# A change to a kernel

A Trainium2 kernel in raw Bass. Each change is traced through the code before it is run; then its result is given, and at the end why.

## The inputs

The reference program's inputs, by name, type and shape:

~~~text
x: float32 [3125, 256]
src: int32 [50000]
dst: int32 [50000]
edge_weight: float32 [50000]
L0_gnn_weight1: float32 [64, 256]
L0_gnn_weight2: float32 [64, 256]
L0_gnn_gamma: float32 [256]
L0_gnn_beta: float32 [256]
L0_ffn_W_gat: float32 [256, 16]
L0_ffn_att_src: float32 [4, 4]
L0_ffn_att_dst: float32 [4, 4]
L0_ffn_b_gat: float32 [16]
L0_ffn_ln_gamma: float32 [16]
L0_ffn_ln_beta: float32 [16]
L0_ffn_W1: float32 [4, 256, 512]
L0_ffn_b1: float32 [4, 512]
L0_ffn_W2: float32 [4, 512, 256]
L0_ffn_b2: float32 [4, 256]
L0_ffn_edge_index: int32 [2, 32768]
L1_gnn_W_qkv: float32 [256, 768]
L1_gnn_b_qkv: float32 [768]
L1_gnn_W_out: float32 [256, 256]
L1_gnn_b_out: float32 [256]
L1_ffn_gate_w: float32 [256, 16]
L1_ffn_gate_b: float32 [16]
L1_ffn_w1: float32 [16, 256, 512]
L1_ffn_b1: float32 [16, 512]
L1_ffn_w2: float32 [16, 512, 256]
L1_ffn_b2: float32 [16, 256]
L1_ffn_gamma: float32 [256]
L1_ffn_beta: float32 [256]
~~~

## The kernel

This version passes the check below. Parts that the changes do not touch are left out, as marked.

~~~python
from contextlib import ExitStack
import concourse.bass as bass
from concourse import mybir
F32 = mybir.dt.float32
BF16 = mybir.dt.bfloat16
I32 = mybir.dt.int32
ALU = mybir.AluOpType
ACT = mybir.ActivationFunctionType
AX = mybir.AxisListType.X
P = 128
N = 3125
D = 256
NT = -(-N // P)
NP = NT * P
TAIL_ROWS = N - (NT - 1) * P
GT = 5
NG = NT // GT
# ... lines 18 to 20 left out
NH = 32
E1 = 50000
J1 = 14
NJ1 = 392
NB1 = NJ1 // J1
FULL1 = E1 // NJ1
REST1 = E1 - FULL1 * NJ1
E2 = 32768
J2 = 16
# ... lines 30 to 36 stand in the diff
        self.eng, self.sem, self.base, self.n, self.start = eng, sem, 0, 0, 0
    def inc(self, ins):
        ins.then_inc(self.sem, 1)
        self.n += 1
    def wait(self):
        if not (isinstance(self.base, int) and self.base + self.n == 0):
            self.eng.wait_ge(self.sem, self.base + self.n)
    def seq(self, ins):
        self.inc(ins)
        self.wait()
    def at(self, i, per):
        if isinstance(i, int) and i == 0:
            self.start = self.base + self.n
        self.base, self.n, self.per = self.start + i * per, 0, per
    def end(self, trips):
        assert self.n == self.per, f"passes count {self.n}, said {self.per}"
        self.base, self.n = self.start + trips * self.per, 0
def loop(eng, trips, body):
    body(0)
    if trips > 1:
        with eng.Fori(1, trips) as i:
            body(i)
def zero(i):
    return isinstance(i, int) and i == 0
def row(tile, t):
    return tile[:, bass.ds(t, 1), :].rearrange("p a d -> p (a d)")
def table_rows(tab):
    return tab.rearrange("(t p) f -> p t f", p=P)
def kernel_body(nc, x, src, dst, edge_weight, g0_w1, g0_w2, g0_gamma, g0_beta, f0_wgat,
# ... lines 66 to 68 left out
    top = ExitStack()
    v, a = nc.vector, nc.scalar
    count = [0]
    def dram(name, shape, dt=F32):
        return nc.dram_tensor(name, shape, dt, kind="Internal").ap()
    def phase():
        ctx = ExitStack()
# ... lines 76 to 82 left out
        def sb(name, shape, dt=F32):
            return ctx.enter_context(nc.sbuf_tensor(name + tag, shape, dt))
        def ps(name, shape, dt=F32):
            return ctx.enter_context(nc.psum_tensor(name + tag, shape, dt))
        def sem(name):
            own_sems.append(nc.alloc_semaphore(name=name + tag))
            return own_sems[-1]
        return ctx, sb, ps, sem
    def keep_sb(ctx, name, shape, dt=F32):
        return ctx.enter_context(nc.sbuf_tensor(name, shape, dt))
    ticks = {}
    def hold(eng, sem, value):
        if isinstance(value, int):
            eng.wait_ge(sem, value)
        else:
            name = str(eng.engine)
            if name not in ticks:
                ticks[name] = top.enter_context(nc.semaphore("tick_" + name.split(".")[-1]))
# ... lines 101 to 106 stand in the diff
        iota_free = keep_sb(top, "iota_free", [P, P])
        iota_part = keep_sb(top, "iota_part", [P, 1])
# ... lines 109 to 131 stand in the diff
        by_dst_tab = dram("by_dst_tab", [P * NJ2, 2], I32)
        key_tab = [dram("key_tab0", [P * NJ1]), dram("key_tab1", [P * NJ2])]
# ... lines 134 to 138 left out
        def start_phase():
            ctx, sb, ps, sem = phase()
            with ctx:
                ii = sb("ii", [P, P], I32)
                ip = sb("ip", [P, 1], I32)
                iotas, made, cleared, x_in = sem("iotas"), sem("made"), sem("cleared"), sem("x_in")
                with nc.Block() as block:
                    @block.gpsimd
                    def _(pool):
                        nc.gpsimd.iota(ii[:, :], pattern=[[1, P]], base=0, channel_multiplier=0).then_inc(iotas, 1)
                        nc.gpsimd.iota(ip[:, :], pattern=[[0, 1]], base=0, channel_multiplier=1).then_inc(iotas, 1)
                    @block.sync
                    def _(sp):
                        sp.dma_start(X[:, 0:NT - 1, :], table_rows(x[0:(NT - 1) * P, :])).then_inc(x_in, 16)
                        sp.wait_ge(cleared, 1)
                        sp.dma_start(X[0:TAIL_ROWS, NT - 1, :], x[(NT - 1) * P:N, :]).then_inc(x_in, 16)
                        sp.wait_ge(x_in, 32)
# ... lines 156 to 166 left out
        def norm_phase(table=None, rows_keep=None, cols_keep=None, project=None):
# ... lines 168 to 174 left out
                stored, copied, group_free = sem("stored"), sem("copied"), sem("group_free")
                if turn:
                    turned, columns = sem("turned"), sem("columns")
# ... lines 178 to 334 left out
                psI, psT = ps("psI", [P, 512]), ps("psTot", [P, 512])
                tot, scan, t1 = sb("tot", [P, NH]), sb("scan", [P, NH]), sb("t1", [P, NH])
                summed, chain = sem("summed"), sem("chain")
                with nc.Block() as block:
                    @block.tensor
                    def _(pe):
                        nc.tensor.matmul(psI[:, 0:NH], upper[:, :], counts[:, :], start=True, stop=True)
                        nc.tensor.matmul(psT[:, 0:NH], ones[:, :], counts[:, :], start=True, stop=True).then_inc(summed, 1)
# ... lines 343 to 370 left out
                    def _(sp):
                        sp.wait_ge(cleared, 1)
                        for tile, dr in ((src1, src), (dst1, dst)):
                            sp.dma_start(tile[0:FULL1, :], dr[0:FULL1 * NJ1].rearrange("(p j) -> p j", j=NJ1)).then_inc(e_in, 16)
                            sp.dma_start(tile[FULL1:FULL1 + 1, 0:REST1], dr[FULL1 * NJ1:E1].unsqueeze(0)).then_inc(e_in, 16)
                        sp.dma_start(nexti[0:FULL1, :], dst.rearrange("(e o) -> e o", o=1)[NJ1:(FULL1 * NJ1 + 1):NJ1, :], allow_slow_non_contiguous=True).then_inc(e_in, 16)
# ... lines 377 to 489 left out
                        psH, psL = ps("psH", [P, 2, 512]), ps("psL", [P, 2, 512])
# ... lines 491 to 623 left out
        def reload_phase(table, NJ, fields, keep, pen, cont):
            ctx, sb, ps, sem = phase()
            with ctx:
                W = table.shape[1]
                rows_in = sb("rows_in", [P, NJ, W], I32)
# ... lines 629 to 631 left out
                with nc.Block() as block:
                    @block.sync
                    def _(sp):
                        grid = table.rearrange("(p j) w -> p j w", j=NJ)
                        sp.dma_start(rows_in[:, :, :], grid).then_inc(r_in, 16)
                        sp.wait_ge(cleared, 1)
                        sp.dma_start(nexti[0:P - 1, :], grid[1:P, 0, 0:1], allow_slow_non_contiguous=True).then_inc(r_in, 16)
                    @block.vector
                    def _(dve):
                        c = Count(dve, chain)
                        c.seq(v.memset(nexti[:, :], -2))
                        dve.sem_inc(cleared, 1)
# ... lines 644 to 649 left out
                        c.wait()
                        run_flags(dve, c, keyf, nextf, NJ, keep, penx, cont, tmp)
# ... lines 652 to 683 stand in the diff
                    @block.vector
                    def _(dve):
                        c = Count(dve, chain)
# ... lines 687 to 698 stand in the diff
                                for j in range(J1):
                                    hold(dve, scaled, b * J1 + j + 1)
                                    prev = carry[:, :] if j == 0 else G[:, s, j - 1, :]
# ... lines 702 to 721 stand in the diff
            with ctx:
                own = sb("own", [P, NT, D])
                HW = NP // 8
# ... lines 725 to 731 left out
                psA, psT = ps("psA", [P, 2, 512]), ps("psT", [P, 2, 512])
                ps1 = ps("ps1", [P, 2, 512])
                h_in, own_in, chain, signed = sem("h_in"), sem("own_in"), sem("chain"), sem("signed")
                hots, tailed, added, turned, columns = sem("hots"), sem("tailed"), sem("added"), sem("turned"), sem("columns")
# ... lines 736 to 751 left out
                    def _(pool):
                        for t in range(NT):
                            pool.indirect_dma_start(out=own[:, t, :], out_offset=None, in_=sum_tab,
                                                    in_offset=bass.IndirectOffsetOnAxis(ap=end0[:, t:t + 1], axis=0)).then_inc(own_in, 16)
# ... lines 756 to 857 left out
        def merge_phase(H, F, tails, cont, endrow, table, agg, self_score=None, self_rows=None, eps=None):
            W, C = 2 * H + F, F // H
# ... lines 860 to 877 left out
                    def _(sp):
                        sp.wait_ge(z_ready, 1)
                        sp.dma_start(table[table.shape[0] - 1:table.shape[0], :], zrow[:, :]).then_inc(z_stored, 16)
                    @block.gpsimd
                    def _(pool):
                        pool.wait_ge(z_stored, 16)
                        for t in range(NT):
                            pool.indirect_dma_start(out=own[:, t, :], out_offset=None, in_=table,
                                                    in_offset=bass.IndirectOffsetOnAxis(ap=endrow[:, t:t + 1], axis=0)).then_inc(own_in, 16)
# ... lines 887 to 989 left out
        def gat_phase(HG, self_score, agg):
            H, F, W = 4, 16, 24
# ... lines 992 to 1015 left out
            with ctx:
                hs, hd = sb("hs", [P, 2, J2, W]), sb("hd", [P, 2, J2, W])
                iS = sb("iS", [P, 2, 2, J2], I32)
                feat, score = sb("feat", [P, F, NJ2]), sb("score", [P, H, NJ2])
                M, AE = sb("M", [P, H, NJ2 + 1]), sb("AE", [P, 2, H, NJ2])
                ST = sb("ST", [P, NJ2, W])
                got = [sem("got0"), sem("got1")]
                staged, spread, args, exps, states, stored, chain = (sem(n) for n in ("staged", "spread", "args", "exps", "states", "stored", "chain"))
# ... lines 1024 to 1071 left out
                    def _(act):
                        act.wait_ge(args, 1)
                        flat = AE[:, :, :, :].rearrange("p n h j -> p (n h j)")
                        a.activation(flat, flat, ACT.Exp).then_inc(exps, 1)
                    @block.sync
                    def _(sp):
                        sp.wait_ge(states, 1)
                        sp.dma_start(gat_tab[0:E2, :].rearrange("(p j) w -> p j w", j=NJ2), ST[:, :, :]).then_inc(stored, 16)
                        sp.wait_ge(stored, 16)
                merge_phase(H, F, ST[:, NJ2 - 1, :], cont2, end2, gat_tab, agg, self_score[:, :, :], HG, 1e-16)
        def router_phase(agg, SC):
            F = 16
            ctx, sb, ps, sem = phase()
            with ctx:
# ... lines 1086 to 1088 left out
                with nc.Block() as block:
                    @block.sync
                    def _(sp):
                        for n, dr in enumerate((f0_bgat, f0_lng, f0_lnb)):
                            sp.dma_start(prm[:, n, :], dr.partition_broadcast(P)).then_inc(prm_in, 16)
                    @block.vector
                    def _(dve):
# ... lines 1096 to 1106 left out
                        dve.sem_inc(vars_, 1)
# ... lines 1108 to 1112 left out
                        c.seq(v.tensor_reduce(SC[:, :, :], A.rearrange("p t (h e) -> p t e h", h=4), AX, ALU.add))
                        c.seq(v.tensor_scalar(SC[:, :, :], SC[:, :, :], 0.25, None, ALU.mult))
                    @block.scalar
# ... lines 1116 to 1127 stand in the diff
                    def _(dve):
                        c = Count(dve, chain)
                        over = lambda t: t.unsqueeze(2).broadcast_to([P, NT, E])
                        numbers = iota_free[:, 0:E].unsqueeze(1).broadcast_to([P, NT, E])
                        for n in range(2):
# ... lines 1133 to 1136 left out
                            c.seq(v.tensor_tensor(mask[n][:, :, :], t1[:, :, :], over(first[:, :]), ALU.is_equal))
                            if n == 0:
# ... lines 1139 to 1144 stand in the diff
                        c.seq(v.tensor_tensor(w[:, 1, :], w[:, 0, :], e2[:, :], ALU.mult))
                        for n in range(2):
                            c.seq(v.tensor_tensor(mask[n][:, :, :], mask[n][:, :, :], over(w[:, n, :]), ALU.mult))
                        c.seq(v.tensor_tensor(G[:, :, :].rearrange("p e t -> p t e"), mask[0][:, :, :], mask[1][:, :, :], ALU.add))
                    @block.scalar
# ... lines 1150 to 1174 stand in the diff
                        nc.tensor.transpose(psA[:, 0, 0:E * FC], b1r[:, :], ident[0:E * FC, 0:E * FC]).then_inc(b1_turned, 1)
                        pe.wait_ge(chain, 1)
                        def body(g):
                            for s in range(GT):
# ... lines 1179 to 1181 left out
                                nc.tensor.transpose(psG[0:E, s % 2, 0:P], gS[:, s, :], ident[:, :]).then_inc(turned, 1)
# ... lines 1183 to 1198 left out
                    def _(dve):
                        dve.wait_ge(b1_turned, 1)
                        v.tensor_copy(b1T[:, :], psA[:, 0, 0:E * FC]).then_inc(chain, 1)
                        dve.wait_ge(chain, 1)
                        def body(g):
                            if not zero(g):
                                hold(dve, turned, g * GT)
                            v.tensor_copy(gS[:, :, :], G[:, :, bass.ds(g * GT, GT)].rearrange("p e t -> p t e")).then_inc(gs, 1)
                            for s in range(GT):
# ... lines 1208 to 1219 stand in the diff
                with nc.Block() as block:
                    @block.sync
                    def _(sp):
                        def body(i):
                            for s in range(2):
                                if not zero(i):
                                    hold(sp, rows_out, NT * (2 * i + s - 1))
                                sp.dma_start(W1s[:, s, :, :], w1[bass.ds(2 * i + s, 1), :, :].rearrange("a (k p) f -> p (a k) f", p=P)).then_inc(w_in[s], 16)
                                sp.dma_start(W2s[:, s, :, :], w2[bass.ds(2 * i + s, 1), :, :].rearrange("a (c p) d -> p (a c) d", p=P)).then_inc(w_in[s], 16)
# ... lines 1229 to 1270 left out
                    def _(act):
                        def body(i, last):
                            for n in range(IT):
# ... lines 1274 to 1276 left out
                                for f in range(FC):
                                    hold(act, hidden, (i * IT + n) * FC + f + 1)
                                    a.activation(hT[:, n % 2, f, :].rearrange("p (a c) -> p a c", a=2), psH4[f % 2][:, :, 0:HN], func,
                                                 bias=b1T[:, bass.ds((2 * i + s) * FC + f, 1)]).then_inc(acted, 1)
                        passes(act, body)
                    @block.vector
                    def _(dve):
                        def body(i, last):
                            for n in range(IT):
                                s, g = n // NG, n % NG
                                for t in range(GT):
                                    hold(dve, rows_out, (i * IT + n) * GT + t + 1)
                                    o = acc[:, g * GT + t, :]
# ... lines 1290 to 1295 stand in the diff
            SCALE = DH ** -0.5
            ctx, sb, ps, sem = phase()
            with ctx:
                Q, KV = sb("Q", [P, 2, J1, D]), sb("KV", [P, 2, J1, 2 * D])
                iS = sb("iS", [P, 2, 2, J1], I32)
                S, pen, M = sb("S", [P, 2, H, J1 + 1]), sb("pen", [P, 2, H, J1 + 1]), sb("M", [P, 2, H, J1 + 1])
                AE, L = sb("AE", [P, 2, 2, H, J1 + 1]), sb("L", [P, 2, H, J1 + 1])
                ST = sb("ST", [P, 2, J1, W])
                tmp = sb("tmp", [P, 2, D])
                got, stored = [sem("got0"), sem("got1")], [sem("stored0"), sem("stored1")]
                staged, read, args, exps, states, chain = (sem(n) for n in ("staged", "read", "args", "exps", "states", "chain"))
# ... lines 1307 to 1388 left out
        def out_phase(agg, XNR):
            H, DH = 8, 32
# ... lines 1391 to 1398 left out
                    def _(sp):
                        sp.dma_start(wo[:, :, :], g1_wout.rearrange("(k p) n -> p k n", p=P)).then_inc(w_in, 16)
                        sp.dma_start(bo[:, :], g1_bout.partition_broadcast(P)).then_inc(w_in, 16)
# ... lines 1402 to 1447 left out
        def last_norm_phase(Y):
            ctx, sb, ps, sem = phase()
            with ctx:
# ... lines 1451 to 1453 left out
                with nc.Block() as block:
                    @block.sync
                    def _(sp):
                        sp.dma_start(gam[:, :], f1_gamma.partition_broadcast(P)).then_inc(p_in, 16)
                        sp.dma_start(bet[:, :], f1_beta.partition_broadcast(P)).then_inc(p_in, 16)
# ... lines 1459 to 1479 left out
                    def _(act):
                        act.wait_ge(stats, 1)
                        a.activation(sd[:, :], mv[:, :, 1], ACT.Sqrt, bias=eps_col[:, :]).then_inc(rooted, 1)
        def finish_phase(tile):
            ctx, sb, ps, sem = phase()
            with ctx:
                out_stored = sem("out_stored")
                with nc.Block() as block:
                    @block.sync
                    def _(sp):
                        sp.dma_start(table_rows(out[0:(NT - 1) * P, :]), tile[:, 0:NT - 1, :]).then_inc(out_stored, 16)
# ... lines 1491 to 1497 stand in the diff
            gnn0_phase()
        if LAST_PHASE >= 2:
            f_ctx = ExitStack()
# ... lines 1501 to 1506 stand in the diff
                with r_ctx:
                    HG = keep_sb(r_ctx, "HG", [P, NT, 24])
                    agg0 = keep_sb(r_ctx, "agg0", [P, NT, 16])
                    self_score = keep_sb(r_ctx, "self_score", [P, NT, 4])
                    SC0 = keep_sb(r_ctx, "SC0", [P, NT, 4])
                    norm_phase(cols_keep=XNT0, project=(f0_wgat, 16, None, HG))
# ... lines 1513 to 1522 stand in the diff
                norm_phase(rows_keep=XNR, project=(g1_wqkv, 3 * D, g1_bqkv, [(q_tab, 0, D), (kv_tab, D, 2 * D)]))
                attention_phase(tails)
                agg1 = keep_sb(x_ctx, "agg1", [P, NT, D])
                merge_phase(8, D, tails[:, :], cont1, end1, att_tab, agg1)
                out_phase(agg1, XNR)
# ... lines 1528 to 1542 stand in the diff
        'L0_ffn_W_gat', 'L0_ffn_att_src', 'L0_ffn_att_dst', 'L0_ffn_b_gat', 'L0_ffn_ln_gamma', 'L0_ffn_ln_beta',
        'L0_ffn_W1', 'L0_ffn_b1', 'L0_ffn_W2', 'L0_ffn_b2', 'L0_ffn_edge_index', 'L1_gnn_W_qkv', 'L1_gnn_b_qkv',
        'L1_gnn_W_out', 'L1_gnn_b_out', 'L1_ffn_gate_w', 'L1_ffn_gate_b', 'L1_ffn_w1', 'L1_ffn_b1', 'L1_ffn_w2',
        'L1_ffn_b2', 'L1_ffn_gamma', 'L1_ffn_beta']
def kernel(**inputs):
# ... lines 1548 to 1553 left out
    for name in _INS:
        arr = _np.ascontiguousarray(inputs[name])
        arrays[f"in_{name}_dram"] = arr
        args.append(nc.dram_tensor(f"in_{name}_dram", arr.shape, _mybir.dt.from_np(arr.dtype), kind="ExternalInput").ap())
# ... lines 1558 to 1561 left out
~~~

## The check

Each version is built for the chip and then run in the instruction-level simulator with its race detector on. The run must end, and the outputs must be finite and agree with the reference within bounds. A version can fail by a data race, a semaphore race, a deadlock, NaN or inf, wrong values, a read of memory that it has not written, or a refusal by the build. The simulator fills memory that was never written with NaN and refuses most reads of bytes that still belong to an earlier tile.

## Change 1, to the kernel above

~~~diff
--- before.py
+++ after.py
@@ -30,7 +30,7 @@
 NJ2 = E2 // P
 NB2 = NJ2 // J2
 PAD_DST = NH * P - 1
-assert NB1 * J1 == NJ1 and NB1 % 2 == 0 and NB2 * J2 == NJ2 and NB2 % 2 == 0
+assert NB1 * J1 == NJ1 and NB1 % 4 == 0 and NB2 * J2 == NJ2 and NB2 % 2 == 0
 LAST_PHASE = 99
 class Count:
     def __init__(self, eng, sem):
@@ -101,6 +101,7 @@
             eng.wait_ge(sem, value)
             eng.sem_inc(ticks[name], 1)
     with top:
+        weights_in = top.enter_context(nc.semaphore("weights_in"))
         X = keep_sb(top, "X", [P, NT, D])
         ident = keep_sb(top, "ident", [P, P])
         ones = keep_sb(top, "ones", [P, P])
@@ -109,23 +110,6 @@
         upper = keep_sb(top, "upper", [P, P])
         below = keep_sb(top, "below", [P, P])
         eps_col = keep_sb(top, "eps_col", [P, 1])
-        src1 = keep_sb(top, "src1", [P, NJ1], I32)
-        dst1 = keep_sb(top, "dst1", [P, NJ1], I32)
-        keep1 = keep_sb(top, "keep1", [P, NJ1])
-        pen1 = keep_sb(top, "pen1", [P, NJ1])
-        cont1 = keep_sb(top, "cont1", [P, 1])
-        end1 = keep_sb(top, "end1", [P, NT], I32)
-        nbr0 = keep_sb(top, "nbr0", [P, NJ1], I32)
-        keep0 = keep_sb(top, "keep0", [P, NJ1])
-        cont0 = keep_sb(top, "cont0", [P, 1])
-        end0 = keep_sb(top, "end0", [P, NT], I32)
-        w0 = keep_sb(top, "w0", [P, NJ1])
-        src2 = keep_sb(top, "src2", [P, NJ2], I32)
-        dst2 = keep_sb(top, "dst2", [P, NJ2], I32)
-        keep2 = keep_sb(top, "keep2", [P, NJ2])
-        pen2 = keep_sb(top, "pen2", [P, NJ2])
-        cont2 = keep_sb(top, "cont2", [P, 1])
-        end2 = keep_sb(top, "end2", [P, NT], I32)
         xn_tab = dram("xn_tab", [NP, D])
         sum_tab = dram("sum_tab", [P * NJ1 + 1, D])
         by_src_tab = dram("by_src_tab", [P * NJ1, 3], I32)
@@ -652,32 +636,33 @@
         def gnn0_phase():
             ctx, sb, ps, sem = phase()
             with ctx:
-                G = sb("G", [P, 2, J1, D])
-                wS, kS = sb("wS", [P, 2, J1]), sb("kS", [P, 2, J1])
-                iS = sb("iS", [P, 2, J1], I32)
+                S = 4
+                G = sb("G", [P, S, J1, D])
+                wS, kS = sb("wS", [P, S, J1]), sb("kS", [P, S, J1])
+                iS = sb("iS", [P, S, J1], I32)
                 carry = sb("carry", [P, D])
                 zrow = sb("zrow", [1, D])
-                got, stored = [sem("got0"), sem("got1")], [sem("stored0"), sem("stored1")]
+                got, stored = [sem(f"got{s}") for s in range(S)], [sem(f"stored{s}") for s in range(S)]
                 staged, cols, scaled, summed = sem("staged"), sem("cols"), sem("scaled"), sem("summed")
                 chain, z_ready, z_stored = sem("chain"), sem("z_ready"), sem("z_stored")
                 with nc.Block() as block:
                     @block.gpsimd
                     def _(pool):
                         def body(i):
-                            for s in range(2):
+                            for s in range(S):
                                 if not zero(i):
                                     hold(pool, stored[s], 16 * i)
-                                nc.gpsimd.tensor_copy(iS[:, s, :], nbr0[:, bass.ds((2 * i + s) * J1, J1)]).then_inc(staged, 1)
-                                hold(pool, staged, 2 * i + s + 1)
+                                nc.gpsimd.tensor_copy(iS[:, s, :], nbr0[:, bass.ds((S * i + s) * J1, J1)]).then_inc(staged, 1)
+                                hold(pool, staged, S * i + s + 1)
                                 for j in range(J1):
                                     pool.indirect_dma_start(out=G[:, s, j, :], out_offset=None, in_=xn_tab,
                                                             in_offset=bass.IndirectOffsetOnAxis(ap=iS[:, s, j:j + 1], axis=0)).then_inc(got[s], 16)
-                        loop(pool, NB1 // 2, body)
+                        loop(pool, NB1 // S, body)
                     @block.scalar
                     def _(act):
-                        with act.Fori(0, NB1 // 2) as i:
-                            for s in range(2):
-                                hold(act, cols, 2 * i + s + 1)
+                        with act.Fori(0, NB1 // S) as i:
+                            for s in range(S):
+                                hold(act, cols, S * i + s + 1)
                                 hold(act, got[s], 16 * J1 * (i + 1))
                                 for j in range(J1):
                                     a.mul(G[:, s, j, :], G[:, s, j, :], wS[:, s, j:j + 1]).then_inc(scaled, 1)
@@ -687,12 +672,12 @@
                         v.memset(zrow[:, :], 0.0).then_inc(z_ready, 1)
                         c.seq(v.memset(carry[:, :], 0.0))
                         def body(i):
-                            c.at(i, 2 * (J1 + 1))
-                            for s in range(2):
-                                b = 2 * i + s
+                            c.at(i, S * (J1 + 1))
+                            for s in range(S):
+                                b = S * i + s
                                 sl = bass.ds(b * J1, J1)
                                 if not zero(i):
-                                    hold(dve, scaled, (b - 1) * J1)
+                                    hold(dve, scaled, (b - S + 1) * J1)
                                 v.tensor_copy(wS[:, s, :], w0[:, sl])
                                 v.tensor_copy(kS[:, s, :], keep0[:, sl]).then_inc(cols, 1)
                                 hold(dve, cols, b + 1)
@@ -702,20 +687,20 @@
                                     c.seq(v.scalar_tensor_tensor(G[:, s, j, :], prev, kS[:, s, j:j + 1], G[:, s, j, :], ALU.mult, ALU.add))
                                 c.seq(v.tensor_copy(carry[:, :], G[:, s, J1 - 1, :]))
                                 dve.sem_inc(summed, 1)
-                        loop(dve, NB1 // 2, body)
-                        c.end(NB1 // 2)
+                        loop(dve, NB1 // S, body)
+                        c.end(NB1 // S)
                     @block.sync
                     def _(sp):
                         sp.wait_ge(z_ready, 1)
                         sp.dma_start(sum_tab[P * NJ1:P * NJ1 + 1, :], zrow[:, :]).then_inc(z_stored, 16)
                         tab = sum_tab[0:P * NJ1, :].rearrange("(p j) f -> p j f", j=NJ1)
-                        with sp.Fori(0, NB1 // 2) as i:
-                            for s in range(2):
-                                sp.wait_ge(summed, 2 * i + s + 1)
-                                sp.dma_start(tab[:, bass.ds((2 * i + s) * J1, J1), :], G[:, s, :, :]).then_inc(stored[s], 16)
+                        with sp.Fori(0, NB1 // S) as i:
+                            for s in range(S):
+                                sp.wait_ge(summed, S * i + s + 1)
+                                sp.dma_start(tab[:, bass.ds((S * i + s) * J1, J1), :], G[:, s, :, :]).then_inc(stored[s], 16)
                         sp.wait_ge(z_stored, 16)
-                        for s in range(2):
-                            sp.wait_ge(stored[s], 16 * (NB1 // 2))
+                        for s in range(S):
+                            sp.wait_ge(stored[s], 16 * (NB1 // S))
                 gnn0_dense(carry)
         def gnn0_dense(tails):
             ctx, sb, ps, sem = phase()
@@ -1116,12 +1101,12 @@
                     def _(act):
                         act.wait_ge(vars_, 1)
                         a.activation(var[:, :], var[:, :], ACT.Sqrt, bias=eps_col[:, :], scale=1.0 / F).then_inc(rooted, 1)
-        def gate_phase(SC, E, G, SC_bias=None):
+        def gate_phase(SC, E, G, chosen=None, weight=None):
             ctx, sb, ps, sem = phase()
             with ctx:
                 t1, mask = sb("t1", [P, NT, E]), [sb("mask0", [P, NT, E]), sb("mask1", [P, NT, E])]
                 m, first = sb("m", [P, 2, NT]), sb("first", [P, NT])
-                e2, w = sb("e2", [P, NT]), sb("w", [P, 2, NT])
+                e2, w = sb("e2", [P, NT]), weight if weight is not None else sb("w", [P, 2, NT])
                 arg, exped, chain = sem("arg"), sem("exped"), sem("chain")
                 with nc.Block() as block:
                     @block.vector
@@ -1139,6 +1124,9 @@
                                 c.seq(v.scalar_tensor_tensor(SC[:, :, :], mask[n][:, :, :], -BIG, SC[:, :, :], ALU.mult, ALU.add))
                         c.seq(v.tensor_tensor(e2[:, :], m[:, 1, :], m[:, 0, :], ALU.subtract))
                         dve.sem_inc(arg, 1)
+                        if chosen is not None:
+                            for n in range(2):
+                                c.inc(v.tensor_copy(chosen[:, n, :, :], mask[n][:, :, :]))
                         dve.wait_ge(exped, 1)
                         c.seq(v.tensor_scalar(w[:, 0, :], e2[:, :], 1.0, None, ALU.add))
                         c.seq(v.reciprocal(w[:, 0, :], w[:, 0, :]))
@@ -1150,25 +1138,26 @@
                     def _(act):
                         act.wait_ge(arg, 1)
                         a.activation(e2[:, :], e2[:, :], ACT.Exp).then_inc(exped, 1)
-        def experts_phase(E, func, XNT, G, w1, b1, w2, b2, acc):
-            FF = w1.shape[2]
-            FC = FF // P
-            HN = GT * P // 2
-            PAIRS, IT = E // 2, 2 * NG
-            ctx, sb, ps, sem = phase()
-            with ctx:
-                b1r, b1T = sb("b1r", [E * FC, P]), sb("b1T", [P, E * FC])
+        def biases_phase(E, G, b1, b2, b1T, acc, table=None):
+            FC = b1.shape[1] // P
+            ctx, sb, ps, sem = phase()
+            with ctx:
+                b1r = sb("b1r", [E * FC, P])
                 b2s, gS, gT = sb("b2s", [E, D]), sb("gS", [P, GT, E]), sb("gT", [E, GT, P])
                 psG, psA = ps("psG", [P, 2, 512]), ps("psA", [P, 2, 512])
+                stored = sem("stored")
                 b_in, b1_turned, gs, turned, gts, biased, added, chain = (
                     sem(n) for n in ("b_in", "b1_turned", "gs", "turned", "gts", "biased", "added", "chain"))
-                W1s, W2s = sb("W1s", [P, 2, 2, FF]), sb("W2s", [P, 2, FC, D])
-                hT = sb("hT", [P, 2, FC, GT * P])
                 with nc.Block() as block:
                     @block.sync
                     def _(sp):
                         sp.dma_start(b1r[:, :], b1.rearrange("e (c p) -> (e c) p", p=P)).then_inc(b_in, 16)
                         sp.dma_start(b2s[:, :], b2).then_inc(b_in, 16)
+                        if table is not None:
+                            with sp.Fori(0, NG) as g:
+                                hold(sp, added, (g + 1) * GT)
+                                sp.dma_start(table_rows(table)[:, bass.ds(g * GT, GT), :], acc[:, bass.ds(g * GT, GT), :]).then_inc(stored, 16)
+                            sp.wait_ge(stored, 16 * NG)
                     @block.tensor
                     def _(pe):
                         pe.wait_ge(b_in, 32)
@@ -1208,12 +1197,16 @@
                                 hold(dve, biased, g * GT + s + 1)
                                 v.tensor_tensor(row(acc, g * GT + s), psA[:, s % 2, 0:D], row(acc, g * GT + s), ALU.add).then_inc(added, 1)
                         loop(dve, NG, body)
-                psH_, psY_ = None, None
-                experts_main(E, func, XNT, G, w1, w2, acc, b1T, W1s, W2s, hT, FF, FC, HN, PAIRS, IT, psG, psA)
-        def experts_main(E, func, XNT, G, w1, w2, acc, b1T, W1s, W2s, hT, FF, FC, HN, PAIRS, IT, psG, psA):
-            ctx, sb, ps, sem = phase()
-            with ctx:
-                psH4 = [psG, psA]
+        def dense_experts_phase(E, func, XNT, G, w1, w2, b1T, acc):
+            FF = w1.shape[2]
+            FC = FF // P
+            HN = GT * P // 2
+            PAIRS, IT = E // 2, 2 * NG
+            ctx, sb, ps, sem = phase()
+            with ctx:
+                W1s, W2s = sb("W1s", [P, 2, 2, FF]), sb("W2s", [P, 2, FC, D])
+                hT = sb("hT", [P, 2, FC, GT * P])
+                psH4 = [ps("psHa", [P, 2, 512]), ps("psHb", [P, 2, 512])]
                 psY = ps("psY", [P, 3, 512])
                 w_in = [sem("w_in0"), sem("w_in1")]
                 hidden, acted, rows_out, rows_read = sem("hidden"), sem("acted"), sem("rows_out"), sem("rows_read")
@@ -1290,6 +1283,223 @@
                                     gate = G[:, bass.ds(2 * i + s, 1), g * GT + t:g * GT + t + 1].rearrange("p a b -> p (a b)")
                                     v.scalar_tensor_tensor(o, psY[:, t % 3, 0:D], gate, o, ALU.mult, ALU.add).then_inc(rows_read, 1)
                         passes(dve, body)
+        E3, FF3 = f1_w1.shape[0], f1_w1.shape[2]
+        FC3 = FF3 // P
+        MAX_BLOCKS = (2 * N + E3 * (P - 1)) // P
+        SLOTS = 4
+        assert MAX_BLOCKS % SLOTS == 0
+        disp_tab = sum_tab
+        y_tab = dram("y_tab", [MAX_BLOCKS * P, D])
+        def load_experts_phase(W1r, W2r):
+            ctx, sb, ps, sem = phase()
+            with ctx:
+                with nc.Block() as block:
+                    @block.scalar
+                    def _(act):
+                        for k in range(2):
+                            act.dma_start(W1r[:, k, :, :], f1_w1[:, k * P:(k + 1) * P, :].rearrange("e p f -> p e f")).then_inc(weights_in, 16)
+                        for f in range(FC3):
+                            act.dma_start(W2r[:, f, :, :], f1_w2[:, f * P:(f + 1) * P, :].rearrange("e p d -> p e d")).then_inc(weights_in, 16)
+        def dispatch_phase(chosen, XNR, pos_out, block_expert):
+            E = E3
+            ctx, sb, ps, sem = phase()
+            with ctx:
+                both, tot, cum, S = (sb(n, [P, E, NT]) for n in ("both", "tot", "cum", "S"))
+                psI, psTot = ps("psI", [P, 512]), ps("psTot", [P, 512])
+                valid, pad_row, k128 = sb("valid", [P, 1]), sb("pad_row", [P, 2]), sb("k128", [P, NT])
+                cnt, blocks, last, off = (sb(n, [P, E]) for n in ("cnt", "blocks", "last", "off"))
+                pf, pos, pick = sb("pf", [P, 2, NT]), sb("pos", [P, 2, NT], I32), sb("pick", [P, NT, E])
+                passed, bf = sb("passed", [P, MAX_BLOCKS + 2, E]), sb("bf", [P, MAX_BLOCKS + 2])
+                chain, marked, summed, placed, moved = (sem(n) for n in ("chain", "marked", "summed", "placed", "moved"))
+                flat = lambda t: t.rearrange("p e t -> p (e t)")
+                over_t = lambda t: t.unsqueeze(2).broadcast_to([P, E, NT])
+                with nc.Block() as block:
+                    @block.tensor
+                    def _(pe):
+                        pe.wait_ge(marked, 1)
+                        nc.tensor.matmul(psI[:, 0:E * NT], upper[:, :], flat(both[:, :, :]), start=True, stop=True)
+                        nc.tensor.matmul(psTot[:, 0:E * NT], ones[:, :], flat(both[:, :, :]), start=True, stop=True).then_inc(summed, 1)
+                    @block.vector
+                    def _(dve):
+                        c = Count(dve, chain)
+                        c.seq(v.tensor_scalar(valid[:, :], iota_part[:, :], float(TAIL_ROWS), None, ALU.is_lt))
+                        for n in range(2):
+                            c.inc(v.tensor_scalar(chosen[:, n, NT - 1, :], chosen[:, n, NT - 1, :], valid[:, 0:1], None, ALU.mult))
+                        for n in range(2):
+                            c.inc(v.tensor_scalar(pad_row[:, n:n + 1], iota_part[:, :], float((MAX_BLOCKS + n) * P + 1), None, ALU.add))
+                        c.inc(v.tensor_scalar(k128[:, :], iota_free[:, 0:NT], float(P), None, ALU.mult))
+                        c.wait()
+                        c.inc(v.tensor_scalar(valid[:, :], valid[:, :], 0.5, None, ALU.is_lt))
+                        c.seq(v.tensor_tensor(both[:, :, :].rearrange("p e t -> p t e"), chosen[:, 0, :, :], chosen[:, 1, :, :], ALU.add))
+                        dve.sem_inc(marked, 1)
+                        c.inc(v.tensor_scalar(pad_row[:, :], pad_row[:, :], valid[:, 0:1], None, ALU.mult))
+                        dve.wait_ge(summed, 1)
+                        c.seq(v.tensor_copy(flat(tot[:, :, :]), psTot[:, 0:E * NT]))
+                        c.inc(v.tensor_tensor_scan(flat(cum[:, :, :]), flat(tot[:, :, :]), flat(tot[:, :, :]), 0.0, ALU.add, ALU.max))
+                        c.seq(v.tensor_reduce(cnt[:, :], tot[:, :, :], AX, ALU.add))
+                        c.seq(v.tensor_tensor(S[:, :, :], over_t(cnt[:, :]), k128[:, :].unsqueeze(1).broadcast_to([P, E, NT]), ALU.is_gt))
+                        c.seq(v.tensor_reduce(blocks[:, :], S[:, :, :], AX, ALU.add))
+                        c.seq(v.tensor_tensor_scan(last[:, :], blocks[:, :], blocks[:, :], 0.0, ALU.add, ALU.max))
+                        c.seq(v.tensor_tensor(off[:, :], last[:, :], blocks[:, :], ALU.subtract))
+                        c.seq(v.scalar_tensor_tensor(off[:, :], off[:, :], float(P), cnt[:, :], ALU.mult, ALU.add))
+                        c.seq(v.tensor_tensor(off[:, :], off[:, :], cum[:, :, NT - 1], ALU.subtract))
+                        c.inc(v.tensor_tensor(tot[:, :, :], cum[:, :, :], tot[:, :, :], ALU.subtract))
+                        c.seq(v.tensor_tensor(S[:, :, :], over_t(off[:, :]), psI[:, 0:E * NT].rearrange("p (e t) -> p e t", t=NT), ALU.add))
+                        c.seq(v.tensor_tensor(S[:, :, :], S[:, :, :], tot[:, :, :], ALU.add))
+                        for n in range(2):
+                            c.seq(v.tensor_tensor(pick[:, :, :], S[:, :, :].rearrange("p e t -> p t e"), chosen[:, n, :, :], ALU.mult))
+                            c.seq(v.tensor_reduce(pf[:, n, :], pick[:, :, :], AX, ALU.add))
+                            c.seq(v.tensor_tensor(pf[:, n, NT - 1:NT], pf[:, n, NT - 1:NT], pad_row[:, n:n + 1], ALU.add))
+                        c.seq(v.tensor_scalar(pf[:, :, :], pf[:, :, :], -1.0, 0.0, ALU.add, ALU.max))
+                        c.seq(v.tensor_copy(pos[:, :, :], pf[:, :, :]))
+                        dve.sem_inc(placed, 1)
+                        c.seq(v.tensor_scalar(pf[:, :, :], pf[:, :, :], float(MAX_BLOCKS * P - 1), None, ALU.min))
+                        c.inc(v.tensor_copy(pos_out[:, :, :], pf[:, :, :]))
+                        KB = MAX_BLOCKS + 2
+                        c.seq(v.tensor_tensor(passed[:, :, :], iota_free[:, 0:KB].unsqueeze(2).broadcast_to([P, KB, E]),
+                                              last[:, :].unsqueeze(1).broadcast_to([P, KB, E]), ALU.is_ge))
+                        c.seq(v.tensor_reduce(bf[:, :], passed[:, :, :], AX, ALU.add))
+                        c.seq(v.tensor_scalar(bf[:, :], bf[:, :], float(E - 1), None, ALU.min))
+                        c.seq(v.tensor_copy(block_expert[:, :], bf[:, :]))
+                    @block.gpsimd
+                    def _(pool):
+                        pool.wait_ge(placed, 1)
+                        for t in range(NT):
+                            for n in range(2):
+                                pool.indirect_dma_start(out=disp_tab, out_offset=bass.IndirectOffsetOnAxis(ap=pos[:, n, t:t + 1], axis=0),
+                                                        in_=XNR[:, t, :], in_offset=None).then_inc(moved, 16)
+                        pool.wait_ge(moved, 16 * 2 * NT)
+        def sparse_experts_phase(block_expert, W1r, W2r, b1T):
+            KB, S = MAX_BLOCKS, SLOTS
+            PASSES = KB // S
+            ctx, sb, ps, sem = phase()
+            with ctx:
+                xb, xT, w1c = sb("xb", [P, S, D]), sb("xT", [P, 2, 2, P]), sb("w1c", [P, 2, 2, FF3])
+                hT, yb = sb("hT", [P, 2, FC3, P]), sb("yb", [P, S, D])
+                psX, psH, psY = ps("psX", [P, 2, 512]), ps("psH", [P, 2, 512]), ps("psY", [P, 2, 512])
+                x_in, y_out = [sem(f"x_in{s}") for s in range(S)], [sem(f"y_out{s}") for s in range(S)]
+                turned, columns, w1_copied, hidden, acted, rows_out, rows_read = (
+                    sem(n) for n in ("turned", "columns", "w1_copied", "hidden", "acted", "rows_out", "rows_read"))
+                disp_rows = disp_tab[0:(KB + S) * P, :].rearrange("(k p) d -> p k d", p=P)
+                y_rows = table_rows(y_tab)
+                def after(eng, sem_, value):
+                    if not isinstance(value, int) or value > 0:
+                        hold(eng, sem_, value)
+                with nc.Block() as block:
+                    @block.sync
+                    def _(sp):
+                        def load(k, s, turns):
+                            sp.dma_start(xb[:, s, :], disp_rows[:, bass.ds(k, 1), :].rearrange("p a d -> p (a d)")).then_inc(x_in[s], 16)
+                        for s in range(S):
+                            load(s, s, 0)
+                        with sp.Fori(0, PASSES) as i:
+                            for s in range(S):
+                                sp.wait_ge(turned, S * i + s + 1)
+                                load(S * i + s + S, s, i)
+                                sp.wait_ge(rows_read, S * i + s + 1)
+                                sp.dma_start(y_rows[:, bass.ds(S * i + s, 1), :].rearrange("p a d -> p (a d)"), yb[:, s, :]).then_inc(y_out[s], 16)
+                        for s in range(S):
+                            sp.wait_ge(y_out[s], 16 * PASSES)
+                            sp.wait_ge(x_in[s], 16 * (PASSES + 1))
+                    @block.tensor
+                    def _(pe):
+                        def turn(k, s, i):
+                            hold(pe, x_in[s], 16 * (i + 1))
+                            after(pe, columns, k - 1)
+                            nc.tensor.transpose(psX[:, s % 2, 0:P], xb[:, s, 0:P], ident[:, :])
+                            nc.tensor.transpose(psX[:, s % 2, P:D], xb[:, s, P:D], ident[:, :]).then_inc(turned, 1)
+                        def up(k, s):
+                            hold(pe, columns, k + 1)
+                            hold(pe, w1_copied, k + 1)
+                            after(pe, acted, k - 1)
+                            for f in range(FC3):
+                                for c in range(2):
+                                    ins = nc.tensor.matmul(psH[:, s % 2, f * P:(f + 1) * P], w1c[:, s % 2, c, f * P:(f + 1) * P],
+                                                           xT[:, s % 2, c, :], start=(c == 0), stop=(c == 1))
+                            ins.then_inc(hidden, 1)
+                        def down(k, s):
+                            e = pe.value_load(block_expert[0:1, bass.ds(k, 1)], min_val=0, max_val=E3 - 1)
+                            hold(pe, acted, k + 1)
+                            after(pe, rows_read, k - 1)
+                            for f in range(FC3):
+                                ins = nc.tensor.matmul(psY[:, s % 2, 0:D], hT[:, s % 2, f, :], W2r[:, f, bass.ds(e, 1), :].rearrange("p a d -> p (a d)"),
+                                                       start=(f == 0), stop=(f == FC3 - 1))
+                            ins.then_inc(rows_out, 1)
+                        turn(0, 0, 0)
+                        turn(1, 1, 0)
+                        pe.wait_ge(weights_in, 16 * (2 + FC3))
+                        up(0, 0)
+                        def body(i):
+                            for s in range(S):
+                                k = S * i + s
+                                up(k + 1, (s + 1) % S)
+                                turn(k + 2, (s + 2) % S, i if s + 2 < S else i + 1)
+                                down(k, s)
+                        loop(pe, PASSES, body)
+                    @block.scalar
+                    def _(act):
+                        def relu(k, s):
+                            e = act.value_load(block_expert[0:1, bass.ds(k, 1)], min_val=0, max_val=E3 - 1)
+                            hold(act, hidden, k + 1)
+                            after(act, rows_out, k - 1)
+                            for f in range(FC3):
+                                ins = a.activation(hT[:, s % 2, f, :], psH[:, s % 2, f * P:(f + 1) * P], ACT.Relu, bias=b1T[:, bass.ds(e * FC3 + f, 1)])
+                            ins.then_inc(acted, 1)
+                        relu(0, 0)
+                        def body(i):
+                            for s in range(S):
+                                relu(S * i + s + 1, (s + 1) % S)
+                        loop(act, PASSES, body)
+                    @block.vector
+                    def _(dve):
+                        def first_weights(k, s):
+                            e = dve.value_load(block_expert[0:1, bass.ds(k, 1)], min_val=0, max_val=E3 - 1)
+                            after(dve, hidden, k - 1)
+                            v.tensor_copy(w1c[:, s % 2, :, :], W1r[:, :, bass.ds(e, 1), :].rearrange("p c a f -> p c (a f)")).then_inc(w1_copied, 1)
+                        def spread(k, s):
+                            hold(dve, turned, k + 1)
+                            after(dve, hidden, k - 1)
+                            v.tensor_copy(xT[:, s % 2, :, :].rearrange("p c t -> p (c t)"), psX[:, s % 2, 0:D]).then_inc(columns, 1)
+                        dve.wait_ge(weights_in, 16 * (2 + FC3))
+                        for k in range(2):
+                            spread(k, k)
+                            first_weights(k, k)
+                        def body(i):
+                            for s in range(S):
+                                k = S * i + s
+                                first_weights(k + 2, (s + 2) % S)
+                                spread(k + 2, (s + 2) % S)
+                                hold(dve, rows_out, k + 1)
+                                if not zero(i):
+                                    hold(dve, y_out[s], 16 * i)
+                                v.tensor_copy(yb[:, s, :], psY[:, s % 2, 0:D]).then_inc(rows_read, 1)
+                        loop(dve, PASSES, body)
+        def combine_phase(pos, weight, ACC):
+            ctx, sb, ps, sem = phase()
+            with ctx:
+                Y = sb("Y", [P, 2, NT, D])
+                rows_in, chain = sem("rows_in"), sem("chain")
+                got = [sem(f"got{g}") for g in range(NG)]
+                with nc.Block() as block:
+                    @block.sync
+                    def _(sp):
+                        sp.dma_start(ACC[:, :, :], table_rows(xn_tab)).then_inc(rows_in, 16)
+                    @block.gpsimd
+                    def _(pool):
+                        for t in range(NT):
+                            for n in range(2):
+                                pool.indirect_dma_start(out=Y[:, n, t, :], out_offset=None, in_=y_tab,
+                                                        in_offset=bass.IndirectOffsetOnAxis(ap=pos[:, n, t:t + 1], axis=0)).then_inc(got[t // GT], 16)
+                    @block.vector
+                    def _(dve):
+                        c = Count(dve, chain)
+                        dve.wait_ge(rows_in, 16)
+                        for g in range(NG):
+                            dve.wait_ge(got[g], 16 * 2 * GT)
+                            for n in range(2):
+                                for t in range(g * GT, (g + 1) * GT):
+                                    c.inc(v.scalar_tensor_tensor(ACC[:, t, :], Y[:, n, t, :], weight[:, n, t:t + 1], ACC[:, t, :], ALU.mult, ALU.add))
+                                c.wait()
         def attention_phase(tails):
             H, DH = 8, 32
             W = 2 * H + D
@@ -1491,7 +1701,13 @@
                         sp.dma_start(out[(NT - 1) * P:N, :], tile[0:TAIL_ROWS, NT - 1, :]).then_inc(out_stored, 16)
                         sp.wait_ge(out_stored, 32)
         start_phase()
-        if LAST_PHASE >= 1:
+        g_ctx = ExitStack()
+        with g_ctx:
+            nbr0 = keep_sb(g_ctx, "nbr0", [P, NJ1], I32)
+            keep0 = keep_sb(g_ctx, "keep0", [P, NJ1])
+            cont0 = keep_sb(g_ctx, "cont0", [P, 1])
+            end0 = keep_sb(g_ctx, "end0", [P, NT], I32)
+            w0 = keep_sb(g_ctx, "w0", [P, NJ1])
             sort_phase(E1, NJ1, J1, src, [dst, edge_weight], key_tab[0], by_src_tab, end0, P * NJ1)
             reload_phase(by_src_tab, NJ1, [(1, nbr0), (2, w0)], keep0, None, cont0)
             norm_phase(table=xn_tab)
@@ -1501,6 +1717,12 @@
             with f_ctx:
                 G0 = keep_sb(f_ctx, "G0", [P, 4, NT])
                 XNT0 = keep_sb(f_ctx, "XNT0", [P, NG, 2, GT * P])
+                src2 = keep_sb(f_ctx, "src2", [P, NJ2], I32)
+                dst2 = keep_sb(f_ctx, "dst2", [P, NJ2], I32)
+                keep2 = keep_sb(f_ctx, "keep2", [P, NJ2])
+                pen2 = keep_sb(f_ctx, "pen2", [P, NJ2])
+                cont2 = keep_sb(f_ctx, "cont2", [P, 1])
+                end2 = keep_sb(f_ctx, "end2", [P, NT], I32)
                 r_ctx = ExitStack()
                 sort_phase(E2, NJ2, J2, f0_edges[1, :], [f0_edges[0, :]], key_tab[1], by_dst_tab, end2, E2)
                 reload_phase(by_dst_tab, NJ2, [(0, dst2), (1, src2)], keep2, pen2, cont2)
@@ -1513,10 +1735,18 @@
                     gat_phase(HG, self_score, agg0)
                     router_phase(agg0, SC0)
                     gate_phase(SC0, 4, G0)
-                experts_phase(4, ACT.Gelu, XNT0, G0, f0_w1, f0_b1, f0_w2, f0_b2, X)
+                b1T0 = keep_sb(f_ctx, "b1T0", [P, 16])
+                biases_phase(4, G0, f0_b1, f0_b2, b1T0, X)
+                dense_experts_phase(4, ACT.Gelu, XNT0, G0, f0_w1, f0_w2, b1T0, X)
         if LAST_PHASE >= 3:
             x_ctx = ExitStack()
             with x_ctx:
+                src1 = keep_sb(x_ctx, "src1", [P, NJ1], I32)
+                dst1 = keep_sb(x_ctx, "dst1", [P, NJ1], I32)
+                keep1 = keep_sb(x_ctx, "keep1", [P, NJ1])
+                pen1 = keep_sb(x_ctx, "pen1", [P, NJ1])
+                cont1 = keep_sb(x_ctx, "cont1", [P, 1])
+                end1 = keep_sb(x_ctx, "end1", [P, NT], I32)
                 graph_phase()
                 XNR = keep_sb(x_ctx, "XNR", [P, NT, D])
                 tails = keep_sb(x_ctx, "att_tails", [P, 16 + D])
@@ -1528,15 +1758,28 @@
         if LAST_PHASE >= 4:
             e_ctx = ExitStack()
             with e_ctx:
+                G1 = keep_sb(e_ctx, "G1", [P, E3, NT])
+                weight1 = keep_sb(e_ctx, "weight1", [P, 2, NT])
+                pos1 = keep_sb(e_ctx, "pos1", [P, 2, NT], I32)
+                block_expert = keep_sb(e_ctx, "block_expert", [P, MAX_BLOCKS + 2], I32)
+                b1T1 = keep_sb(e_ctx, "b1T1", [P, E3 * FC3])
+                w_ctx = ExitStack()
+                with w_ctx:
+                    W1r = keep_sb(w_ctx, "W1r", [P, 2, E3, FF3])
+                    W2r = keep_sb(w_ctx, "W2r", [P, FC3, E3, D])
+                    load_experts_phase(W1r, W2r)
+                    r_ctx = ExitStack()
+                    with r_ctx:
+                        XNR = keep_sb(r_ctx, "XNR1", [P, NT, D])
+                        SC1 = keep_sb(r_ctx, "SC1", [P, NT, E3])
+                        chosen = keep_sb(r_ctx, "chosen", [P, 2, NT, E3])
+                        norm_phase(rows_keep=XNR, project=(f1_gw, E3, f1_gb, SC1))
+                        gate_phase(SC1, E3, G1, chosen, weight1)
+                        dispatch_phase(chosen, XNR, pos1, block_expert)
+                        biases_phase(E3, G1, f1_b1, f1_b2, b1T1, XNR, table=xn_tab)
+                    sparse_experts_phase(block_expert, W1r, W2r, b1T1)
                 ACC = keep_sb(e_ctx, "ACC", [P, NT, D])
-                G1 = keep_sb(e_ctx, "G1", [P, 16, NT])
-                XNT1 = keep_sb(e_ctx, "XNT1", [P, NG, 2, GT * P])
-                r_ctx = ExitStack()
-                with r_ctx:
-                    SC1 = keep_sb(r_ctx, "SC1", [P, NT, 16])
-                    norm_phase(rows_keep=ACC, cols_keep=XNT1, project=(f1_gw, 16, f1_gb, SC1))
-                    gate_phase(SC1, 16, G1)
-                experts_phase(16, ACT.Relu, XNT1, G1, f1_w1, f1_b1, f1_w2, f1_b2, ACC)
+                combine_phase(pos1, weight1, ACC)
                 last_norm_phase(ACC)
         finish_phase(X)
 _INS = ['x', 'src', 'dst', 'edge_weight', 'L0_gnn_weight1', 'L0_gnn_weight2', 'L0_gnn_gamma', 'L0_gnn_beta',
~~~

### Trace

1. Hunks in order.
- The `NB1 % 4` assert.
- `weights_in`, a semaphore in `top`.
- The index tiles (`src1`…`end2`) leave `top`.
- `gnn0_phase` goes from 2 slots to `S = 4`: `G`, `wS`, `kS`, `iS`, `got`, `stored`.
- `gate_phase` gains `chosen` and `weight`.
- `experts_phase` splits into `biases_phase` and `dense_experts_phase`.
- New phases: load, dispatch, sparse and combine, with DRAM `y_tab` and the alias `disp_tab = sum_tab`.
- The driver re-nests lifetimes and uses the sparse path for the 16 experts of layer 1.

2. gnn0 counts. NB1 = 392/14 = 28, so there are 7 trips. `c.at(i, S * (J1 + 1))` is 60; each slot does 14 `scalar_tensor_tensor` calls plus one carry copy = 15, and 4·15 = 60. The assert in `end` holds. In `hold(dve, scaled, (b - S + 1) * J1)`, b = 4 gives 14: block 0's multiplies, the last readers of `wS[:,0]`. b = 27 gives 336, which covers block 23. Pool refills slot s after `stored[s] >= 16*i`: trip 1 waits 16, trip 6 waits 96. SP ends on 16·7. ACT waits for 16·14·(i+1), the full total of the slot's gathers, and no later gather on that semaphore is issued before the store. Each is closed by its own wait.

3. gate. Could `chosen` be copied after the masks are scaled, or could the scaling overtake the copy? The copies are `c.inc`, and the following `c.seq(v.tensor_scalar(w[:, 0...` waits on a total that includes them, before `mask[n]` is multiplied. The masks themselves were waited by earlier `seq` calls. `w` aliases `weight1` with the same shape [P,2,NT].

4. biases and dense. The SP table loop waits `added >= (g+1)*5`, then stores group g, while DVE is on later groups and so disjoint bytes. The end is 16·NG = 80. PSUM: biases 4 banks; dense 2+2+3 = 7. `b1T0` [P,16] must equal E·FC; the dense phase indexes it by `(2*i+s)*FC+f`. FF is `w1.shape[2]`, 512 by the input list, so FC is 4 and E·FC is 16. Lines 1183 to 1198 are left out.

5. Sizes. E3 is 16 by the old call. MAX_BLOCKS = (6250 + 2032)//128 = 64, divisible by 4. The sum of ceil(cnt/128) cannot exceed 64. `disp_tab` needs (64+4)·128 = 8704 rows of 50177.

6. Dispatch arithmetic. TAIL_ROWS = 53, so `valid` zeroes tile 24 for partitions 53 and up. `both` holds 0/1, 400 columns, within one bank. Scan: (tot + state) max tot is a running sum. `off` = start·128 + cnt − cumulative end = start·128 − exclusive total before e. Then S = off + psI + (cum − tot): a rank starting at 1 if `upper` is inclusive, made 0-based by the −1. Where `upper` is filled is left out; `pad_row` also carries a +1. `cnt > 128t` over 25 values gives ceil(cnt/128). `passed` counts experts with last ≤ k, capped at 15.

7. Do padding rows collide? pad_row is 8193+p or 8321+p, less 1: 8192..8319 and 8320..8447, all distinct and under 8704. The DMA page's warning about repeated scatter indices does not bite. For gathers, the min sets them to 8191, a written row of `y_tab`.

8. Ordering in dispatch. `valid` is overwritten after `c.wait()`, once the `chosen` multiplies are done. `pad_row` times `valid` comes after a `seq` covering the new `valid`. `pos` is waited before `sem_inc(placed)`. `pos_out` is covered by later `seq` calls, and `block_expert` ends on one. The scatters read `XNR`; `moved` reaches 16·50 before the block ends, so biases may then alter `XNR`. psI has no increment of its own, but it precedes psTot on TensorE, where matmuls complete in program order.

9. Are unfilled rows of the blocks never written? gnn0 stored all 50176 rows plus the zero row in `sum_tab`, so blocks contain finite stale rows. Their results land in `y_tab` rows that nobody gathers except 8191, for padding tokens whose output rows are not stored by `finish_phase`. Finite, so no NaN seen there.

10. Sparse, start. PE: turn 0, turn 1, up 0; body k=0: up 1, turn 2, down 0. DVE: spread and weights 0, 1; body: `first_weights(2)` needs hidden 1 (up 0), `spread(2)` needs turned 3 (turn 2), then rows_out 1. ACT: relu 0, then relu 1 needs hidden 2. up 1 needs columns 2 and w1_copied 2, both from the prologue. down 0 needs acted 1. Nothing circular.

11. Middle, k = 10 (i=2, s=2). up 11 waits columns 12, w1_copied 12, acted 10 (psH slot 1 freed by relu 9). turn 12 uses slot 0 with x_in 16·4: loads 0, 4, 8, 12, right. columns ≥ 11 frees psX. down 10 waits acted 11, rows_read 9. relu 11 waits rows_out 10 (down 9 freed hT slot 1). DVE reuses `yb[2]` after y_out[2] ≥ 32: stores 2 and 6. SP loads block 14 after turned 11.

12. Last, k = 63. up 64, turn 65 (slot 1, x_in 16·17; SP made 1+16 loads). `block_expert` is indexed to 65 of 66. The last load is block 67 of 68. Final waits are 256 and 272. relu 64 needs hidden 65, which is given.

13. PSUM: psX, psH and psY take 6 banks; writer and reader of one bank are ordered by turned/columns, hidden/acted, rows_out/rows_read. Each f group in psH closes before the next start clears the bits, so no partial sum is lost. psH's slice limits FC3 to 4.

14. Weight DMAs run on across phases. Does anything read early? PE and DVE both wait 16·(2+FC3), the exact total, and `phase` owns only its own semaphores. Whether lines 76 to 82 tolerate a phase with no semaphores is left out.

15. Space. With FC3 = 4 the weights are 65536·2 = 131072 bytes; X and XNR 51200; the smaller keeps roughly 10 KB: about 192 KB, leaving about 20 KB of about 212,800 bytes for the norm phase. Its locals are not printed, so no total can be formed. Combine's Y (51200) comes after `w_ctx` closes.

16. Combine. `got[g]` waits 16·10, the full total. Each n pass ends with `c.wait()` before the next one accumulates on the same rows. `xn_tab` was fully stored. Names such as `src1` are assigned in `kernel_body` before `graph_phase()` is called, so the closures resolve.

17. Weighing. No printed line fails. The riskiest new access is the dynamic reuse of `xb`, `w1c` and `hT`; `sp.wait_ge(turned, S * i + s + 1)` and the `hidden`/`rows_out` waits at k−1 close it. What remains is hidden: norm locals, the `upper` convention, register use of `value_load`. The forecast is a pass.

Verdict before the run: it passes the check (chance of passing: 75 in 100).

### Result

The version passed the check.

## Why change 1 passed

A near version failed with a data race:

~~~text
RaceCondition: Single-core race (core 0)
WRITE(sum_tab) without proper synchronization with prior op WRITE(sum_tab) that updates moved_35 to 784, but this WRITE only waited on moved_35 >= 0 since its last clear or decrement (480 increments before that are not counted). Both are SDMA packets (numbered per (queue, engine) ring, over the whole run, in the order their producers registered them): prior is packet #2459 on SWDGE queue 0 (qPoolDynamic) engine 5; current is packet #2460 on SWDGE queue 0 (qPoolDynamic) engine 5: same ring (engine 5), but no packet from #2459 up to (not including) #2460 carries DMB or WB, and a bit on the later [cut]
[cut]
~~~

From that version to this one:

~~~diff
--- before.py
+++ after.py
@@ -1307,5 +1307,5 @@
                 both, tot, cum, S = (sb(n, [P, E, NT]) for n in ("both", "tot", "cum", "S"))
                 psI, psTot = ps("psI", [P, 512]), ps("psTot", [P, 512])
-                valid, pad_row, k128 = sb("valid", [P, 1]), sb("pad_row", [P, 1]), sb("k128", [P, NT])
+                valid, pad_row, k128 = sb("valid", [P, 1]), sb("pad_row", [P, 2]), sb("k128", [P, NT])
                 cnt, blocks, last, off = (sb(n, [P, E]) for n in ("cnt", "blocks", "last", "off"))
                 pf, pos, pick = sb("pf", [P, 2, NT]), sb("pos", [P, 2, NT], I32), sb("pick", [P, NT, E])
@@ -1326,5 +1326,6 @@
                         for n in range(2):
                             c.inc(v.tensor_scalar(chosen[:, n, NT - 1, :], chosen[:, n, NT - 1, :], valid[:, 0:1], None, ALU.mult))
-                        c.inc(v.tensor_scalar(pad_row[:, :], iota_part[:, :], float(MAX_BLOCKS * P + 1), None, ALU.add))
+                        for n in range(2):
+                            c.inc(v.tensor_scalar(pad_row[:, n:n + 1], iota_part[:, :], float((MAX_BLOCKS + n) * P + 1), None, ALU.add))
                         c.inc(v.tensor_scalar(k128[:, :], iota_free[:, 0:NT], float(P), None, ALU.mult))
                         c.wait()
@@ -1332,5 +1333,5 @@
                         c.seq(v.tensor_tensor(both[:, :, :].rearrange("p e t -> p t e"), chosen[:, 0, :, :], chosen[:, 1, :, :], ALU.add))
                         dve.sem_inc(marked, 1)
-                        c.inc(v.tensor_tensor(pad_row[:, :], pad_row[:, :], valid[:, :], ALU.mult))
+                        c.inc(v.tensor_scalar(pad_row[:, :], pad_row[:, :], valid[:, 0:1], None, ALU.mult))
                         dve.wait_ge(summed, 1)
                         c.seq(v.tensor_copy(flat(tot[:, :, :]), psTot[:, 0:E * NT]))
@@ -1349,5 +1350,5 @@
                             c.seq(v.tensor_tensor(pick[:, :, :], S[:, :, :].rearrange("p e t -> p t e"), chosen[:, n, :, :], ALU.mult))
                             c.seq(v.tensor_reduce(pf[:, n, :], pick[:, :, :], AX, ALU.add))
-                            c.seq(v.tensor_tensor(pf[:, n, NT - 1:NT], pf[:, n, NT - 1:NT], pad_row[:, :], ALU.add))
+                            c.seq(v.tensor_tensor(pf[:, n, NT - 1:NT], pf[:, n, NT - 1:NT], pad_row[:, n:n + 1], ALU.add))
                         c.seq(v.tensor_scalar(pf[:, :, :], pf[:, :, :], -1.0, 0.0, ALU.add, ALU.max))
                         c.seq(v.tensor_copy(pos[:, :, :], pf[:, :, :]))
~~~

The easiest place to break is the set of 50 scatters in `dispatch_phase`. Nothing waits between them: one `pool.wait_ge(moved, 16 * 2 * NT)` stands after them all, so any two must write different rows of `sum_tab`.

Real tokens get distinct ranks inside distinct expert ranges. The 75 padding tokens of tile 24 (partitions 53 to 127) have `chosen` zeroed, so only `pad_row` places them. `float((MAX_BLOCKS + n) * P + 1)`, after the −1, gives rows 8245 to 8319 for n = 0 and 8373 to 8447 for n = 1. These are distinct from each other, above the 8192 block rows and below the 8704 rows read.

The near version had a single column, `float(MAX_BLOCKS * P + 1)`, so both scatters of tile 24 wrote rows 8245 to 8319. Its message fits: 784 = 16·49 is the 49th scatter, t = 24 with n = 0. The current write is then likely the 50th, n = 1. Both are on one ring with no wait between them.

The message supplies the verdict: being on the same ring does not order the writes of two packets without a barrier bit. The DMA page agrees that descriptors start in order but only the completion semaphore orders their writes. The widened tile, the second column, the `tensor_scalar` product and the `pad_row[:, n:n + 1]` read together separate the rows.

The trace in hindsight. Step 7 decided it, by showing that the two padding ranges are distinct. It named the warning about repeated indices within one DMA, while the near version's race was between two DMAs; the distinct rows answer both. Its "8192..8319 and 8320..8447" is false for padding rows: only partitions 53 to 127 keep `pad_row`, giving 8245..8319 and 8373..8447. Step 17 placed the greatest risk in `xb`, `w1c` and `hT`, whose counts recheck correctly. The pass settles for this run the doubts about space, `upper`, `value_load` and the phase without semaphores. Steps 4, 6, 14 and 15 rested in part on left-out lines. Chip behaviour was not run.

To carry over. When several indirect scatters go out with only a final wait, check that their target rows are disjoint across all the DMAs, including the rows given to padding entries, since queue order does not order their writes.
